# A change to a kernel

A Trainium2 kernel in raw Bass. Each change is traced through the code before it is run; then its result is given, and at the end why.

## The inputs

From the reference program:

~~~python
kernel_name = 'mk_seq_postln_d1_jaxref_r8_0adee2'
~~~

The reference program's inputs, by name, type and shape:

~~~text
L0_attn_x: float32 [4, 1024, 128]
L0_attn_Wq: float32 [128, 128]
L0_attn_Wk: float32 [128, 128]
L0_attn_Wv: float32 [128, 128]
L0_attn_Wo: float32 [128, 128]
L0_attn_Wg1: float32 [128, 8]
L0_attn_Wg2: float32 [8, 128]
L0_attn_ln_w: float32 [128]
L0_attn_ln_b: float32 [128]
L0_ffn_gate_w: float32 [128, 8]
L0_ffn_Wg: float32 [8, 128, 352]
L0_ffn_Wu: float32 [8, 128, 352]
L0_ffn_Wd: float32 [8, 352, 128]
L0_ffn_Sg: float32 [128, 176]
L0_ffn_Su: float32 [128, 176]
L0_ffn_Sd: float32 [176, 128]
~~~

## The kernel

This version passes the check below. Parts that the changes do not touch are left out, as marked.

~~~python
import math
from contextlib import ExitStack
import numpy as np
import concourse.bass as bass
from concourse import mybir
TOKENS, CH, HEADS, HD = 4096, 128, 16, 8
P = 128
H = P // 2
TILES = TOKENS // P
SEQ = 1024
BATCH_TILES = SEQ // P
EPS = 1e-5
U = 4
EXPERTS, TOP, INNER, SHARED = 8, 2, 352, 176
IC = 3
SC = 2
SLOTS = 2 * P
REGION = TOKENS + SLOTS
SLOT_TILES = (TOP * TOKENS + EXPERTS * (SLOTS - 1)) // SLOTS
DUMMY = SLOT_TILES - TOP * TOKENS // SLOTS
ROW = 132
DEST, WEIGHT = 128, 129
# ... lines 23 to 29 stand in the diff
DEVIATION_CUTS = (0, 2, 4, 6, 7, 8)
DEVIATION_LAG = 1
FINALS_ON_ACT = 6
YROWS = TOP * TOKENS + (EXPERTS + DUMMY) * SLOTS
FAR_BELOW = -3.0e38
def head_of_turned(f):
    p, r, j = f // H, f % H // 32, f % 32 // HD
    return 2 * (4 * r + j) + p
def constants():
    f = np.float32
    d = HD
    inv = (f(1.0) / np.power(f(10000.0), np.arange(0, d, 2, dtype=f) / f(d))).astype(f)
    ang = (np.arange(SEQ, dtype=f)[:, None] * inv[None, :]).astype(f).astype(np.float64)
    cos = np.concatenate([np.cos(ang), np.cos(ang)], -1)
    sin = np.concatenate([-np.sin(ang), np.sin(ang)], -1)
    tab = lambda a: np.tile(a.reshape(BATCH_TILES, P, d).transpose(1, 0, 2), (1, TOKENS // SEQ, 1)).reshape(P, TILES * d)
    row = np.arange(P)
    tri = (row[:, None] % H) <= np.arange(H)[None, :]
    own = head_of_turned(row)[:, None] == (row[None, :] // HD)
    center = 0.5 * (np.eye(P) - 1.0 / P)
    parts = {"cos": tab(cos), "sin": tab(sin), "tri": tri, "own": own, "center": center, "identity": np.eye(P),
             "countdown": np.tile(EXPERTS - np.arange(EXPERTS)[None, :], (P, 1)),
             "first": np.tile(np.arange(EXPERTS)[None, :] * REGION, (P, 1)),
             "row": np.arange(P)[:, None],
             "small": np.tile(np.array([[CH * EPS, EPS, -0.5]]), (P, 1))}
    at, n = {}, 0
    for k, a in parts.items():
        at[k] = (n, a.shape[1]); n += a.shape[1]
    return np.concatenate([np.asarray(a, f) for a in parts.values()], 1), at
def index_constants():
    p = np.arange(P)[:, None, None]
    pairs = (np.arange(TOP)[None, None, :] * TOKENS + np.arange(TILES)[None, :, None] * P + p).reshape(P, -1)
    return pairs.astype(np.int32)
def pad_rows():
    rows = np.zeros(((EXPERTS + DUMMY) * SLOTS, ROW), np.int32)
    rows[:, DEST] = TOP * TOKENS + np.arange(len(rows))
# ... lines 66 to 72 stand in the diff
    f32, f16, i32, u32 = mybir.dt.float32, mybir.dt.float16, mybir.dt.int32, mybir.dt.uint32
    ALU, ACT, AX = mybir.AluOpType, mybir.ActivationFunctionType, mybir.AxisListType
    ctx = ExitStack()
    with ctx:
        sb = lambda n, s, d=f32: ctx.enter_context(nc.sbuf_tensor(n, s, d))
        ps = lambda n, s, d=f32: ctx.enter_context(nc.psum_tensor(n, s, d))
# ... lines 79 to 86 stand in the diff
        w_gate = sb("w_gate", [P, P])
        g1T = sb("g1T", [HD, P])
        g2 = sb("g2", [HD, P])
        ln_w_b = sb("ln_w_b", [P, 2])
        wo = sb("wo", [P, P])
        wo_scaled = sb("wo_scaled", [P, P])
        ones = sb("ones", [P, P])
        ln_b_cols = sb("ln_b_cols", [P, P])
        rhs2 = sb("rhs2", [P, 2 * P])
        bias_row = sb("bias_row", [P, P])
        router_w = sb("router_w", [P, EXPERTS])
        router_w_hi = sb("router_w_hi", [P, EXPERTS], f16)
        router_w_lo = sb("router_w_lo", [P, EXPERTS], f16)
        silu_warm = sb("silu_warm", [P, 1])
        x_sb = sb("x_sb", [P, TILES, P])
        x1_rows = sb("x1_rows", [P, TILES, TOP, ROW])
        x1T = sb("x1T", [P, 2, TOKENS], f16)
# ... lines 104 to 109 left out
        v_rows = sb("v_rows", [P, KR, P])
        v_spread = sb("v_spread", [P, VR, 2, 8, 32])
        masked_energies = sb("masked_energies", [P, 2, 2, 512])
        states = sb("states", [P, 2, 2 * P])
        gate_tanh = sb("gate_tanh", [P, GR, P])
        gated_out = sb("gated_out", [P, 2, P])
        squares_out = sb("squares_out", [P, P])
        stat = sb("stat", [P, 2, 3])
        var_eps = sb("var_eps", [P, 2])
        rstd = sb("rstd", [P, 2, 2])
# ... lines 120 to 126 stand in the diff
        top_score = sb("top_score", [P, R])
        one_hot = sb("one_hot", [P, 2, TOP, R, EXPERTS])
        chosen = sb("chosen", [P, 2, R + 1, EXPERTS], f16)
# ... lines 130 to 136 stand in the diff
        pair_counts = sb("pair_counts", [P, EXPERTS])
        counts_up = sb("counts_up", [P, EXPERTS], i32)
        tiles_int = sb("tiles_int", [P, EXPERTS], i32)
        tile_sums = [sb(f"tile_sums{n}", [P, EXPERTS]) for n in range(4)]
        ended = sb("ended", [P, EXPERTS])
        ended_tiles = sb("ended_tiles", [P, EXPERTS])
        entry = sb("entry", [P, 8])
        tile_entries = sb("tile_entries", [P, 2], i32)
        tile_list = sb("tile_list", [1, 2 * P], i32)
        FFN_LOADS = 16 * (3 + 2 + IC)
        ffn_staged = sb("ffn_staged", [P, EXPERTS, 2, INNER])
        w_hi = sb("w_hi", [P, EXPERTS, 2, IC * P], f16)
        w_lo = sb("w_lo", [P, EXPERTS, 2, IC * P], f16)
# ... lines 150 to 154 left out
        shared_hi = sb("shared_hi", [P, 2, SC * P], f16)
        shared_lo = sb("shared_lo", [P, 2, SC * P], f16)
# ... lines 157 to 165 left out
        slots_T = sb("slots_T", [P, 2, 2, SLOTS], f16)
# ... lines 167 to 170 left out
        y0 = x1_flat[:, 0:TILES * P].rearrange("p (t c) -> p t c", c=P)
        y1 = x1_flat[:, TILES * P:2 * TILES * P].rearrange("p (t c) -> p t c", c=P)
        final_parts = sb("final_parts", [P, TILES, 6])
        final_mean_var = sb("final_mean_var", [P, TILES, 2])
        final_var = sb("final_var", [P, TILES])
        final_inverse = sb("final_inverse", [P, TILES])
        final_shift = sb("final_shift", [P, TILES])
        rows = nc.dram_tensor("rows", [(EXPERTS + 1) * REGION, ROW], f32).ap()
        ydram = nc.dram_tensor("ydram", [YROWS, P], f32).ap()
        b_in = ps("b_in", [P, 512])
        b_turn = ps("b_turn", [P, 1024])
        b_es = ps("b_es", [P, 2, 512])
        b_so = ps("b_so", [P, 1024])
        b_p = ps("b_p", [P, 512])
        state_before, first_half_kv = b_so[:, 384:512], b_so[:, 512:640]
        outT = b_so[:, 640:768]
        gate_ps = b_turn[:, 6 * P:7 * P]
# ... lines 188 to 194 stand in the diff
        y_ps = b_p[:, 0:SLOTS]
        up_banks = [(b_es[:, 0, :], b_es[:, 1, :], b_so[:, 0:512]), (b_turn[:, 0:512], b_turn[:, 512:], b_so[:, 512:])]
        weights_loaded = sem("weights_loaded")
        x_loaded = sem("x_loaded")
        indices_loaded = sem("indices_loaded")
        ffn_loaded = sem("ffn_loaded")
        warm_zeroed = sem("warm_zeroed")
        setup_act = sem("setup_act")
        setup_products = sem("setup_products")
        setup_dve = sem("setup_dve")
# ... lines 205 to 221 left out
        gated = sem("gated")
        bank_p_written = sem("bank_p_written")
        squares_summed = sem("squares_summed")
        var_eps_done = sem("var_eps_done")
        powers_done = sem("powers_done")
        x_biased = sem("x_biased")
        x_summed = sem("x_summed")
        x1_stats = sem("x1_stats")
        x1_moments = sem("x1_moments")
        x1_shift_done = sem("x1_shift_done")
# ... lines 232 to 245 stand in the diff
        table_made = sem("table_made")
        table_loaded = sem("table_loaded")
        fill_rows_stored = sem("fill_rows_stored")
        dummy_rows_stored = sem("dummy_rows_stored")
        shared_gate_done = sem("shared_gate_done")
        shared_up_done = sem("shared_up_done")
        shared_silu_done = sem("shared_silu_done")
        shared_hidden_done = sem("shared_hidden_done")
        shared_y_done = sem("shared_y_done")
        shared_added = sem("shared_added")
# ... lines 256 to 276 left out
        masked = [sem(f"masked{r}") for r in range(2)]
        slots_loaded = [sem(f"slots_loaded{k}") for k in range(U)]
        rows_scattered = [sem(f"rows_scattered{k}") for k in range(R)]
        yscaled = [sem(f"yscaled{k}") for k in range(U)]
        y_scattered = [sem(f"y_scattered{k}") for k in range(U)]
        results_loaded = [sem(f"results_loaded{k}") for k in range(FINALS)]
        block = ctx.enter_context(nc.Block())
        def tile(t):
            return 0 <= t < TILES
        def quad_routed(s):
            t = s - 5
            return t // R if tile(t) and t % R == R - 1 else None
        def slot_steps(eng, body, n, after, peel):
            for i in range(peel):
                for j in range(U):
                    body(i, j)
            with eng.Fori(peel, n // U) as i:
                for j in range(U):
                    body(i, j)
            for step in range(n // U * U, n + after):
                body(step // U, step % U)
        def exists(t, n=SLOT_TILES):
            return not isinstance(t, int) or 0 <= t < n
        def stage(i, j, lag):
# ... lines 301 to 303 left out
        def _(sp):
# ... lines 305 to 313 left out
            sp.dma_start(rows[EXPERTS * REGION:EXPERTS * REGION + DUMMY * SLOTS, :], pads[EXPERTS * SLOTS:, :]).then_inc(dummy_rows_stored, 16)
# ... lines 315 to 327 left out
            for t in range(XR, TILES):
# ... lines 329 to 333 left out
            for e in range(EXPERTS // 2):
                end = sp.value_load(ends[0:1, e:e + 1], min_val=0, max_val=EXPERTS * REGION)
# ... lines 336 to 339 left out
            for k in range(R):
                sp.wait_ge(rows_scattered[k], 32 * QUADS)
# ... lines 342 to 344 left out
            def load(i, j):
                t = U * i + j
                at = sp.value_load(tile_list[0:1, bass.ds(2 * t, 1)], min_val=0, max_val=EXPERTS * REGION + (DUMMY - 1) * SLOTS)
# ... lines 348 to 356 left out
            for q in range(FINALS):
                for c, dst in enumerate((y0, y1)):
# ... lines 359 to 368 left out
        def _(pe):
            pe.wait_ge(weights_loaded, 128)
            pe.wait_ge(setup_dve, 6)
# ... lines 372 to 385 left out
            def turn(t):
# ... lines 387 to 392 left out
                for j in range(4):
                    nc.tensor.transpose(b_turn[:, j * P:(j + 1) * P], q_spread[:, t % 2, j * P:(j + 1) * P], C("identity"))
                nc.tensor.transpose(b_turn[:, 4 * P:5 * P], roped[:, t % KR, P:2 * P], C("identity"))
                nc.tensor.transpose(b_turn[:, 5 * P:6 * P], roped[:, t % KR, 0:P], C("identity")).then_inc(turned, 1)
# ... lines 397 to 411 left out
            def state(t):
# ... lines 413 to 419 left out
                if t % BATCH_TILES:
                    k = (t - 1) % KR
                    nc.tensor.matmul(state_before, roped[:, k, P:2 * P], v_rows[:, k, :], start=(t % BATCH_TILES == 1), stop=True, skip_group_check=True)
                nc.tensor.matmul(first_half_kv, roped[0:H, t % KR, P:2 * P], v_rows[0:H, t % KR, :], start=True, stop=True).then_inc(states_done, 1)
            def attend(t):
                if not tile(t):
                    return
                pe.wait_ge(states_masked, t + 2 if tile(t + 1) else TILES)
                pe.wait_ge(masked[0], t + 1); pe.wait_ge(masked[1], t + 1)
                first = t % BATCH_TILES == 0
                qT = turns[:, t % TR, 5 * P:6 * P]
                if not first:
                    nc.tensor.matmul(outT, states[:, t % 2, 0:P], qT, start=True, stop=False, skip_group_check=True)
                nc.tensor.matmul(outT[:, H:P], states[:, t % 2, P:2 * P], qT[:, H:P], start=first, stop=False, skip_group_check=True)
                for b in range(2):
                    for c in range(2):
                        for a in range(4):
                            i = 2 * a + b
                            scores = masked_energies[:, t % 2, i // 4, 256 * c + H * (i % 4):256 * c + H * (i % 4) + H]
                            mm = nc.tensor.matmul(outT[32 * a:32 * a + 32, H * c:H * c + H], v_spread[:, t % VR, c, i, :], scores,
                                                  start=False, stop=(b == 1), tile_position=(0, 32 * a), skip_group_check=True)
# ... lines 441 to 456 stand in the diff
                if tile(s - 5):
                    t = s - 5
                    o = logits_ps[:, (t % R) * EXPERTS:(t % R + 1) * EXPERTS]
                    xh, xl = x1T[:, 0, t * P:(t + 1) * P], x1T[:, 1, t * P:(t + 1) * P]
# ... lines 461 to 472 stand in the diff
                if tile(s - 2):
                    pe.wait_ge(gated, s - 1)
                    last = nc.tensor.matmul(projected_out, gated_out[:, s % 2, :], rhs2[:, :], start=True, stop=True)
                last.then_inc(bank_p_written, 1)
            def shared_up(q):
                for c in range(SC):
                    if q:
                        pe.wait_ge(shared_hidden_done, 2 * q - 1 + c)
                    for gu in range(2):
# ... lines 482 to 497 left out
            def shared(q):
                if q == 0:
                    pe.wait_ge(weights_hi_done, 1); pe.wait_ge(weights_lo_done, 1)
                    pe.wait_ge(weights_padded, 4); pe.wait_ge(ffn_loaded, FFN_LOADS)
                    pe.wait_ge(masked[0], TILES); pe.wait_ge(masked[1], TILES)
                    pe.wait_ge(gate_tanh_done, TILES); pe.wait_ge(turns_copied, TILES)
                    pe.wait_ge(v_done, TILES)
                if q < QUADS:
                    pe.wait_ge(x1T_lo_done, R * q + R); pe.wait_ge(x1T_hi_done, R * q + R)
# ... lines 507 to 510 left out
            nc.tensor.matmul(b_p[:, 0:P], C("center"), wo_scaled[:, :], start=True, stop=True)
            nc.tensor.matmul(b_p[:, P:2 * P], g1T[:, :], g2[:, :], start=True, stop=True)
            nc.tensor.matmul(b_p[:, 2 * P:3 * P], ln_b_cols[:, :], wo[:, :], start=True, stop=True).then_inc(setup_products, 1)
            proj(1)
            pe.wait_ge(setup_act, 4)
            turn(0)
            proj(2)
            for s in range(LAST_STEP + 1):
# ... lines 519 to 526 left out
            for q in range(LAST_STEP + 1 - SHARED_FROM, QUADS + 1):
                shared(q)
            pe.wait_ge(table_loaded, 16)
            pe.wait_ge(shared_hidden_done, 2 * QUADS); pe.wait_ge(shared_added, QUADS)
            pe.wait_ge(weights_hi_done, 1 + EXPERTS); pe.wait_ge(weights_lo_done, 1 + EXPERTS)
            pe.wait_ge(rank_read, QUADS)
            def slot_turn(i, j, lag):
# ... lines 534 to 539 left out
                for b in range(2):
                    mm = nc.tensor.transpose(slots_T_ps[:, b * P:(b + 1) * P], slot_rows[:, k, b, 0:P], C("identity"))
# ... lines 542 to 544 left out
            def up(i, j, e):
# ... lines 546 to 571 left out
            def experts(i, j):
                t = U * i + j
                last_owner = owner[j - 1] if j else (expert_of(t - 1) if exists(t - 1) else None)
                if exists(t):
                    owner[j] = expert_of(t)
                    up(i, j, owner[j])
# ... lines 578 to 581 left out
        def _(act):
            act.dma_start(g1T[:, :], Wg1T).then_inc(weights_loaded, 16)
            act.dma_start(g2[:, :], Wg2).then_inc(weights_loaded, 16)
            act.dma_start(half[:, :], halves).then_inc(weights_loaded, 16)
# ... lines 586 to 589 left out
            nc.scalar.activation(rhs2[:, 0:P], C("center"), ACT.Copy).then_inc(setup_act, 1)
# ... lines 591 to 606 left out
            def spread_q(t):
# ... lines 608 to 612 left out
                to = bass.AP(q_spread, offset=(t % 2) * 4 * P, ap=[[2 * 4 * P, P], [32, 4], [P + HD, 4], [1, HD]])
                nc.scalar.activation(to, roped[:, t % KR, 0:P].rearrange("p (g j d) -> p g j d", g=4, j=4), ACT.Copy).then_inc(q_spread_done, 1)
# ... lines 615 to 624 left out
            def x1T_hi(t):
                if not tile(t):
                    return
                nc.scalar.activation(x1T[:, 0, t * P:(t + 1) * P], x1T_ps, ACT.Copy).then_inc(x1T_hi_done, 1)
            def squares(t):
                if not tile(t):
                    return
                if tile(t - 1):
                    act.wait_ge(squares_summed, t)
                if tile(t - 2):
                    act.wait_ge(var_eps_done, t - 1)
                nc.scalar.activation(squares_out[:, :], projected_out[:, 0:P], ACT.Square, accum_out=stat[:, t % 2, 0:1]).then_inc(squares_summed, 1)
            def normalise(t):
# ... lines 638 to 640 left out
                both = x_plus[:, t % 2, :].unsqueeze(1).broadcast_to([P, TOP, P])
                nc.scalar.activation(x1_rows[:, t, :, 0:P], both, ACT.Identity, scale=rstd[:, 1 - t % 2, 1:2], bias=x1_shift[:, t % 2:t % 2 + 1]).then_inc(x1_done, 1)
            def weigh(g):
                act.wait_ge(gap_done, g + 1)
                nc.scalar.activation(gap_tanh[:, :], gap[:, g % 2, :], ACT.Tanh, scale=0.5).then_inc(gap_tanh_done, 1)
                act.wait_ge(gap_tanh_done, g + 1)
                for c in range(TOP):
                    ins = nc.scalar.activation(x1_rows[:, R * g:R * g + R, c, WEIGHT:WEIGHT + 1], gap_tanh[:, :].unsqueeze(2), ACT.Copy,
                                               scale=(0.5, -0.5)[c], bias=0.5)
                ins.then_inc(weighed, 1)
# ... lines 651 to 656 left out
            def shared(q):
                for c in range(SC):
# ... lines 659 to 661 left out
                    elif q == 0 and c == 0:
                        act.wait_ge(attended, TILES)
# ... lines 664 to 667 left out
            nc.scalar.activation(w_gate[:, :], b_p[:, P:2 * P], ACT.Copy).then_inc(setup_act, 1)
            nc.scalar.activation(rhs2[:, P:], b_p[:, 0:P], ACT.Copy, scale=math.sqrt(CH)).then_inc(setup_act, 1)
            nc.scalar.activation(bias_row[:, :], b_p[:, 2 * P:3 * P], ACT.Copy).then_inc(setup_act, 1)
# ... lines 671 to 673 left out
            spread_q(1)
            silu_qk(2); v_copy(2)
            for s in range(LAST_STEP + 1):
                spread_q(s + 2)
                if tile(s - 2) or tile(s - 4):
                    act.wait_ge(bank_p_written, s - 1)
                x1T_hi(s - 4)
                squares(s - 2)
                if tile(s + 3):
                    silu_qk(s + 3)
# ... lines 684 to 691 stand in the diff
                    shared(s - SHARED_FROM)
            act.wait_ge(table_made, 1)
            for e in range(EXPERTS // 2, EXPERTS):
                end = act.value_load(ends[0:1, e:e + 1], min_val=0, max_val=EXPERTS * REGION)
                act.dma_start(rows[bass.ds(end, SLOTS), :], pads[e * SLOTS:(e + 1) * SLOTS, :]).then_inc(fill_rows_stored, 16)
            for q in range(LAST_STEP + 1 - SHARED_FROM, QUADS):
                shared(q)
            def slots_hi(i, j, lag):
                ok, t, k, r = stage(i, j, lag)
                if not ok:
# ... lines 702 to 734 left out
        def _(dve):
            dve.wait_ge(weights_loaded, 128)
            for a in range(2):
                nc.vector.tensor_copy(w_qkv[:, a * P:(a + 1) * P].rearrange("c (p i d) -> c p i d", p=2, d=HD),
                                      w_raw[:, a * P:(a + 1) * P].rearrange("c (i p d) -> c p i d", p=2, d=HD)).then_inc(setup_dve, 1)
            nc.vector.tensor_copy(w_qkv[:, 2 * P:], w_raw[:, 2 * P:]).then_inc(setup_dve, 1)
            nc.vector.tensor_scalar(wo_scaled[:, :], wo[:, :], ln_w_b[:, 0:1], None, ALU.mult).then_inc(setup_dve, 1)
            nc.vector.memset(ones[:, :], 1.0).then_inc(setup_dve, 1)
            dve.wait_ge(setup_dve, 5)
            nc.vector.tensor_scalar(ln_b_cols[:, :], ones[:, :], ln_w_b[:, 1:2], None, ALU.mult).then_inc(setup_dve, 1)
            def rope_cos(t):
# ... lines 746 to 751 left out
                cos = const_sb[:, CONST_AT["cos"][0] + t * HD:CONST_AT["cos"][0] + (t + 1) * HD].unsqueeze(1).broadcast_to([P, 2 * HEADS, HD])
                nc.vector.tensor_tensor(roped[:, t % KR, :].rearrange("p (h d) -> p h d", d=HD),
                                        qk[:, t % KR, :].rearrange("p (h d) -> p h d", d=HD), cos, ALU.mult).then_inc(cos_done, 1)
            def rope_add(t):
# ... lines 756 to 758 left out
                nc.vector.tensor_tensor(roped[:, t % KR, :], roped[:, t % KR, :], turned_qk[:, t % 2, :], ALU.add).then_inc(roped_done, 1)
            def mask(t, r):
# ... lines 761 to 765 left out
                tri = C("tri").unsqueeze(1).broadcast_to([P, 8, H])
                nc.vector.tensor_tensor(masked_energies[:, t % 2, r, :].rearrange("p (b n) -> p b n", n=H),
                                        b_es[:, r, :].rearrange("p (b n) -> p b n", n=H), tri, ALU.mult).then_inc(masked[r], 1)
            def mask_states(t):
# ... lines 770 to 774 left out
                if t % BATCH_TILES:
                    nc.vector.tensor_tensor(states[:, t % 2, :].rearrange("p (a n) -> p a n", a=2), b_so[:, 384:640].rearrange("p (a n) -> p a n", a=2),
                                            C("own").unsqueeze(1).broadcast_to([P, 2, P]), ALU.mult).then_inc(states_masked, 1)
                else:
                    nc.vector.tensor_tensor(states[:, t % 2, P:2 * P], first_half_kv, C("own"), ALU.mult).then_inc(states_masked, 1)
            def gate(t):
# ... lines 781 to 783 left out
                if tile(t - 2):
                    dve.wait_ge(bank_p_written, t - 1)
                nc.vector.scalar_tensor_tensor(out=gated_out[:, t % 2, :], in0=gate_tanh[:, t % GR, :], scalar=1.0, in1=outT,
                                               op0=ALU.add, op1=ALU.mult).then_inc(gated, 1)
            def add_x(t):
# ... lines 789 to 795 left out
                nc.vector.scalar_tensor_tensor(out=x_plus[:, t % 2, :], in0=projected_out[:, P:2 * P], scalar=rstd[:, t % 2, 0:1], in1=x_sb[:, t, :],
                                               op0=ALU.mult, op1=ALU.add).then_inc(x_summed, 1)
            def x1_shifted(t):
# ... lines 799 to 801 left out
                nc.vector.scalar_tensor_tensor(out=x1_shift[:, t % 2:t % 2 + 1], in0=stat[:, 1 - t % 2, 1:2], scalar=-1.0, in1=rstd[:, 1 - t % 2, 1:2],
                                               op0=ALU.mult, op1=ALU.mult).then_inc(x1_shift_done, 1)
# ... lines 804 to 811 left out
                dve.wait_ge(x1_stats, t + 1)
                nc.vector.bn_aggr(stat[:, 1 - t % 2, 1:3], moment_parts[:, t % 2, :]).then_inc(x1_moments, 1)
            def x1T_lo(t):
                if not tile(t):
                    return
                dve.wait_ge(x1T_hi_done, t + 1)
                nc.vector.tensor_tensor(x1T[:, 1, t * P:(t + 1) * P], x1T_ps, x1T[:, 0, t * P:(t + 1) * P], ALU.subtract).then_inc(x1T_lo_done, 1)
            link = [0]
            def route(ins):
# ... lines 821 to 855 stand in the diff
                dve.wait_ge(shared_y_done, q + 1)
                nc.vector.tensor_tensor(x_sb[:, R * q:R * q + R, :], shared_y[q % 2].rearrange("p (t c) -> p t c", t=R), x1_rows[:, R * q:R * q + R, 0, 0:P],
                                        ALU.add).then_inc(shared_added, 1)
            def shared(q):
                if q == 0:
                    dve.wait_ge(attended, TILES); dve.wait_ge(x1_done, TILES - 1)
                for c in range(SC if q < QUADS else 0):
                    dve.wait_ge(shared_up_done, 2 * q + c + 1); dve.wait_ge(shared_silu_done, 2 * q + c + 1)
                    if q >= 2 and c == 0:
                        dve.wait_ge(shared_y_done, q - 1)
                    nc.vector.tensor_tensor(shared_hidden_T[:, q % 2, c, :], shared_silu_T[:, q % 2, c, :],
                                            shared_up_banks[2 + c], ALU.mult).then_inc(shared_hidden_done, 1)
                if q:
                    shared_add(q - 1)
            table_link = [0]
            def table():
                def chain(ins):
# ... lines 873 to 879 stand in the diff
                chain(nc.vector.tensor_scalar(tiles_int[:, :], counts_up[:, :], SLOTS.bit_length() - 1, None, ALU.logical_shift_right))
                chain(nc.vector.tensor_copy(tile_sums[0][:, :], tiles_int[:, :]))
                for n in range(3):
                    d = 1 << n
                    nc.vector.tensor_copy(tile_sums[n + 1][:, 0:d], tile_sums[n][:, 0:d]).then_inc(table_step, 1)
                    table_link[0] += 1
                    chain(nc.vector.tensor_tensor(tile_sums[n + 1][:, d:], tile_sums[n][:, d:], tile_sums[n][:, 0:EXPERTS - d], ALU.add))
                chain(nc.vector.tensor_scalar(ended[:, :], tile_sums[3][:, :], C("row"), None, ALU.is_le))
                chain(nc.vector.tensor_tensor(ended_tiles[:, :], ended[:, :], tile_sums[0][:, :], ALU.mult))
                chain(nc.vector.tensor_reduce(entry[:, 0:1], ended[:, :], AX.X, ALU.add))
                chain(nc.vector.tensor_reduce(entry[:, 1:2], ended_tiles[:, :], AX.X, ALU.add))
                chain(nc.vector.tensor_tensor(entry[:, 2:3], C("row"), entry[:, 1:2], ALU.subtract))
                chain(nc.vector.tensor_scalar(entry[:, 3:4], entry[:, 2:3], float(SLOTS), None, ALU.mult))
                chain(nc.vector.tensor_scalar(entry[:, 4:5], entry[:, 0:1], float(REGION), None, ALU.mult))
                chain(nc.vector.tensor_tensor(entry[:, 5:6], entry[:, 3:4], entry[:, 4:5], ALU.add))
                chain(nc.vector.tensor_scalar(entry[:, 6:7], entry[:, 0:1], float(EXPERTS - 1), None, ALU.min))
                nc.vector.tensor_copy(tile_entries[:, :], entry[:, 5:7]).then_inc(table_made, 1)
# ... lines 897 to 907 stand in the diff
            nc.vector.memset(shared_lo[:, :, SHARED:], 0.0).then_inc(weights_padded, 1)
            dve.wait_ge(indices_loaded, 16); dve.wait_ge(setup_pool, 4)
            nc.vector.tensor_copy(x1_rows[:, :, :, DEST:DEST + 1].bitcast(i32), destinations[:, :].rearrange("p (t c) -> p t c", c=TOP).unsqueeze(3)).then_inc(destinations_set, 1)
            for s in range(LAST_STEP + 1):
                mask_states(s)
                rope_add(s + 2)
                for r in range(2):
                    mask(s, r)
# ... lines 916 to 925 stand in the diff
                gate(s - 1)
                if s == LAST_STEP:
                    table()
                if s >= SHARED_FROM:
                    shared(s - SHARED_FROM)
            for q in range(LAST_STEP + 1 - SHARED_FROM, QUADS + 1):
                shared(q)
            def evac(i, j, lag):
                ok, t, k, r = stage(i, j, lag)
# ... lines 935 to 942 left out
            def hidden(i, j, c):
# ... lines 944 to 947 left out
                ins = nc.vector.tensor_tensor(hidden_T[:, j % 2, c, :], silu_gate[:, j % 2, c, :], up_banks[j % 2][c][:, SLOTS:], ALU.mult)
# ... lines 949 to 956 left out
            def final_scale(n):
                cols = slice(FT * DEVIATION_CUTS[n], FT * DEVIATION_CUTS[n + 1])
                dve.wait_ge(final_recip, n + 1)
                if DEVIATION_CUTS[n] >= FINALS_ON_ACT:
                    for t in range(FT * DEVIATION_CUTS[n], FT * DEVIATION_CUTS[n + 1]):
                        nc.vector.tensor_scalar(x_sb[:, t, :], x_sb[:, t, :], final_mean_var[:, t, 0:1], final_inverse[:, t:t + 1],
                                                ALU.subtract, ALU.mult).then_inc(last_normalised, 1)
                    return
                nc.vector.scalar_tensor_tensor(out=final_shift[:, cols], in0=final_mean_var[:, cols, 0], scalar=-1.0, in1=final_inverse[:, cols],
                                               op0=ALU.mult, op1=ALU.mult).then_inc(final_rstd, 1)
            for q in range(FINALS):
# ... lines 968 to 970 left out
                else:
                    dve.wait_ge(results_loaded[0], 32)
                    nc.vector.tensor_tensor(x_sb[:, a:b, :], x_sb[:, a:b, :], y0[:, a:b, :], ALU.add).then_inc(first_half_added, 1)
                    dve.wait_ge(first_half_added, 1)
                nc.vector.tensor_tensor(x_sb[:, a:b, :], x_sb[:, a:b, :], y1[:, a:b, :], ALU.add).then_inc(second_added, 1)
# ... lines 976 to 985 left out
        def _(pool):
# ... lines 987 to 992 left out
            def rope_sin(t):
# ... lines 994 to 999 left out
                sin = sin.unsqueeze(1).broadcast_to([P, 2 * HEADS, 2, HD // 2])
                swapped = bass.AP(qk, offset=(t % KR) * 2 * P + HD // 2, ap=[[KR * 2 * P, P], [HD, 2 * HEADS], [-(HD // 2), 2], [1, HD // 2]])
                nc.gpsimd.tensor_tensor(turned_qk[:, t % 2, :].rearrange("p (h s d) -> p h s d", s=2, d=HD // 2), swapped, sin, ALU.mult).then_inc(sin_done, 1)
            def powers(s):
                if not (tile(s - 2) or tile(s - 3)):
                    return
                if tile(s - 2):
                    pool.wait_ge(squares_summed, s - 1)
# ... lines 1008 to 1011 left out
                small = C("small")
                nc.gpsimd.tensor_tensor(var_eps[:, :], bass.AP(stat, offset=3 * (s % 2), ap=[[6, P], [2, 2]]), small[:, 0:2], ALU.add).then_inc(var_eps_done, 1)
                pool.wait_ge(var_eps_done, s - 1)
                nc.gpsimd.tensor_tensor(rstd[:, s % 2, :], var_eps[:, :], small[:, 2:3].broadcast_to([P, 2]), ALU.pow).then_inc(powers_done, 1)
# ... lines 1016 to 1020 left out
            def bias(g):
                if g == 0:
                    pool.wait_ge(x_loaded, 64); pool.wait_ge(setup_act, 4)
                xq = x_sb[:, R * g:R * g + R, :]
                nc.gpsimd.tensor_tensor(xq, xq, bias_row[:, :].unsqueeze(1).broadcast_to([P, R, P]), ALU.add).then_inc(x_biased, 1)
# ... lines 1026 to 1033 left out
            ready = []
            for s in range(LAST_STEP + 1):
                first = ready.pop(0) if ready else None
                if first is not None:
                    scatter(first, 0)
                powers(s)
                if first is not None:
                    scatter(first, 1)
                rope_sin(s + 3)
                if s % R == 0 and tile(s):
# ... lines 1044 to 1051 stand in the diff
                pool.wait_ge(table_made, 1); pool.wait_ge(yscaled[j], n)
                for b in range(2):
                    nc.gpsimd.indirect_dma_start(out=ydram, out_offset=bass.IndirectOffsetOnAxis(ap=slot_meta[:, j, b, 0:1].bitcast(u32), axis=0),
                                                 in_=scaled_y[:, j, b, :], in_offset=None).then_inc(y_scattered[j], 16)
            with pool.Fori(1, SLOT_TILES // U + 1) as n:
                for j in range(U):
                    scatter_results(j, n)
            for j in range(SLOT_TILES % U):
                scatter_results(j, SLOT_TILES // U + 1)
            def inverse_deviation(n):
                cols, small = slice(FT * DEVIATION_CUTS[n], FT * DEVIATION_CUTS[n + 1]), C("small")
                width = FT * (DEVIATION_CUTS[n + 1] - DEVIATION_CUTS[n])
                pool.wait_ge(final_moments, FT * DEVIATION_CUTS[n + 1])
                nc.gpsimd.tensor_tensor(final_var[:, cols], final_mean_var[:, cols, 1],
                                        small[:, 1:2].broadcast_to([P, width]), ALU.add).then_inc(final_var_eps, 1)
                pool.wait_ge(final_var_eps, n + 1)
                nc.gpsimd.tensor_tensor(final_inverse[:, cols], final_var[:, cols], small[:, 2:3].broadcast_to([P, width]), ALU.pow).then_inc(final_recip, 1)
            for q in range(1, FINALS):
                a, b = FT * q, FT * (q + 1)
                pool.wait_ge(results_loaded[q], 32)
                nc.gpsimd.tensor_tensor(x_sb[:, a:b, :], x_sb[:, a:b, :], y0[:, a:b, :], ALU.add).then_inc(first_added, 1)
# ... lines 1073 to 1077 left out
def kernel(**inputs):
# ... lines 1079 to 1085 left out
    data = dict(
        x=x, xT=x.T, Wqkv=_np.concatenate([a("Wq"), a("Wk"), a("Wv")], 1), Wg1T=a("Wg1").T, Wg2=a("Wg2"), Wo=a("Wo"),
# ... lines 1088 to 1100 left out
~~~

## The check

Each version is built for the chip and then run in the instruction-level simulator with its race detector on. The run must end, and the outputs must be finite and agree with the reference within bounds. A version can fail by a data race, a semaphore race, a deadlock, NaN or inf, wrong values, a read of memory that it has not written, or a refusal by the build. The simulator fills memory that was never written with NaN and refuses most reads of bytes that still belong to an earlier tile.

## Change 1, to the kernel above

~~~diff
--- before.py
+++ after.py
@@ -23,7 +23,8 @@
 R = 4
 QUADS = TILES // R
 XR, KR, TR, VR, GR = 4, 4, 3, 5, 3
-LAST_STEP = TILES + 5
+SECOND_LAG, RANK_LAG = 1, 2
+LAST_STEP = TILES + 4 + RANK_LAG
 SHARED_FROM = TILES + 1
 SPLIT_FROM = 10
 FINALS, FT = 8, TILES // 8
@@ -66,7 +67,8 @@
     return rows.view(np.float32)
 def half_constants():
     r = np.arange(P)
-    return np.concatenate([np.eye(P), r[:, None] < r[None, :], np.ones((P, P))], 1).astype(np.float16)
+    first = np.where(r[:, None] == 0, np.arange(EXPERTS)[None, :] * REGION, 0)
+    return np.concatenate([r[:, None] < r[None, :], np.ones((P, P)), first], 1).astype(np.float16)
 _, CONST_AT = constants()
 CONST_W = sum(w for _, w in CONST_AT.values())
 def build(nc, x, xT, Wqkv, Wg1T, Wg2, Wo, ln, gate_w, Wg, Wu, Wd, Sgu, Sd, consts, halves, indices, pads, out):
@@ -79,8 +81,8 @@
         sem = lambda n: ctx.enter_context(nc.semaphore(n))
         const_sb = sb("const_sb", [P, CONST_W])
         C = lambda k: const_sb[:, CONST_AT[k][0]:CONST_AT[k][0] + CONST_AT[k][1]]
-        half = sb("half", [P, 3 * P], f16)
-        earlier_tokens, all_ones = half[:, P:2 * P], half[:, 2 * P:]
+        half = sb("half", [P, 2 * P + EXPERTS], f16)
+        earlier_tokens, all_ones, first_places = half[:, 0:P], half[:, P:2 * P], half[:, 2 * P:]
         destinations = sb("destinations", [P, TOP * TILES], i32)
         w_raw = sb("w_raw", [P, 3 * P])
         w_qkv = sb("w_qkv", [P, 3 * P])
@@ -120,7 +122,6 @@
         x1_shift = sb("x1_shift", [P, 2])
         x_plus = sb("x_plus", [P, 2, P])
         moment_parts = sb("moment_parts", [P, 2, 6])
-        logits = sb("logits", [P, R, EXPERTS])
         rest_logits = sb("rest_logits", [P, R, EXPERTS])
         top_logits = sb("top_logits", [P, TOP, R])
         is_top = sb("is_top", [P, R, EXPERTS])
@@ -130,7 +131,6 @@
         gap = sb("gap", [P, 2, R])
         gap_tanh = sb("gap_tanh", [P, R])
         base = sb("base", [P, EXPERTS])
-        expert_places = sb("expert_places", [P, R, EXPERTS])
         picked_places = sb("picked_places", [P, TOP, R, EXPERTS])
         place = sb("place", [P, QUADS, TOP, R], u32)
         ends = sb("ends", [P, EXPERTS], i32)
@@ -188,7 +188,9 @@
         projected_out = b_p[:, 0:2 * P]
         x1T_ps = b_p[:, 2 * P:3 * P]
         logits_ps = b_p[:, 3 * P:3 * P + R * EXPERTS]
-        rank_ps = b_p[:, 3 * P + R * EXPERTS:3 * P + (2 * R + 1) * EXPERTS]
+        rank_ps = b_p[:, 3 * P + R * EXPERTS:3 * P + 2 * R * EXPERTS]
+        ends_ps = b_p[:, 3 * P + 2 * R * EXPERTS:3 * P + (2 * R + 1) * EXPERTS]
+        countdown_ps = b_p[:, 3 * P + (2 * R + 1) * EXPERTS:3 * P + (2 * R + 2) * EXPERTS]
         shared_up_banks = [b_es[:, 0, :], b_es[:, 1, :], b_turn[:, 0:512], b_turn[:, 512:]]
         shared_y = [b_in[:, :], b_so[:, 0:512]]
         slots_T_ps = b_in[:, 0:SLOTS]
@@ -232,14 +234,15 @@
         x1_done = sem("x1_done")
         x1T_hi_done = sem("x1T_hi_done")
         x1T_lo_done = sem("x1T_lo_done")
-        logits_copied = sem("logits_copied")
+        logits_read = sem("logits_read")
+        marks_summed = sem("marks_summed")
+        countdown_set = sem("countdown_set")
         route_step = sem("route_step")
         choice_marked = sem("choice_marked")
         gap_done = sem("gap_done")
         gap_tanh_done = sem("gap_tanh_done")
         weighed = sem("weighed")
         rank_read = sem("rank_read")
-        base_set = sem("base_set")
         placed = sem("placed")
         destinations_set = sem("destinations_set")
         table_step = sem("table_step")
@@ -441,16 +444,16 @@
                 mm.then_inc(attended, 1)
             def bank_p(s):
                 routed = quad_routed(s - 1)
-                if not (tile(s - 2) or tile(s - 5) or routed is not None):
+                if not (tile(s - 2) or tile(s - 5) or quad_routed(s - RANK_LAG) is not None):
                     return
                 if tile(s - 3):
                     pe.wait_ge(x_summed, s - 2)
                 if tile(s - 5):
                     pe.wait_ge(x1T_hi_done, s - 4); pe.wait_ge(x1T_lo_done, s - 4)
                 if routed is not None:
-                    pe.wait_ge(logits_copied, routed + 1)
-                if quad_routed(s - 2) is not None:
-                    pe.wait_ge(rank_read, quad_routed(s - 2) + 1)
+                    pe.wait_ge(logits_read, routed + 1)
+                if quad_routed(s - RANK_LAG - 1) is not None:
+                    pe.wait_ge(rank_read, quad_routed(s - RANK_LAG - 1) + 1)
                 last = None
                 if s == 5:
                     pe.wait_ge(setup_dve, 9)
@@ -461,12 +464,23 @@
                     nc.tensor.matmul(o, xh, router_w_hi[:, :], start=True, stop=False)
                     nc.tensor.matmul(o, xl, router_w_hi[:, :], start=False, stop=False)
                     last = nc.tensor.matmul(o, xh, router_w_lo[:, :], start=False, stop=True)
-                if routed is not None:
-                    pe.wait_ge(choice_marked, routed + 1)
-                    marks = chosen[:, routed % 2, :, :].rearrange("p t e -> p (t e)")
+                ranked = quad_routed(s - RANK_LAG)
+                if ranked is not None:
+                    pe.wait_ge(choice_marked, ranked + 1)
+                    if ranked:
+                        pe.wait_ge(marks_summed, ranked)
+                    marks = chosen[:, ranked % 2, 0:R, :].rearrange("p t e -> p (t e)")
+                    earlier_marks = chosen[:, ranked % 2, R:, :].broadcast_to([P, R, EXPERTS])
                     nc.tensor.matmul(rank_ps, earlier_tokens, marks, start=True, stop=True)
-                    for d in range(1, R + 1):
-                        last = nc.tensor.matmul(rank_ps[:, d * EXPERTS:], all_ones, marks[:, 0:(R + 1 - d) * EXPERTS], start=False, stop=True, skip_group_check=True)
+                    for d in range(1, R):
+                        nc.tensor.matmul(rank_ps[:, d * EXPERTS:], all_ones, marks[:, 0:(R - d) * EXPERTS], start=False, stop=True, skip_group_check=True)
+                    ranks = rank_ps.rearrange("p (t e) -> p t e", e=EXPERTS)
+                    nc.tensor.matmul(ranks, all_ones, first_places.unsqueeze(1).broadcast_to([P, R, EXPERTS]), start=False, stop=True, skip_group_check=True)
+                    last = nc.tensor.matmul(ranks, all_ones, earlier_marks, start=False, stop=True, skip_group_check=True)
+                    if ranked == QUADS - 1:
+                        for t in range(R + 1):
+                            nc.tensor.matmul(ends_ps, all_ones, chosen[:, ranked % 2, t, :], start=(t == 0), stop=False)
+                        last = nc.tensor.matmul(ends_ps, all_ones, first_places, start=False, stop=True)
                 if tile(s - 4):
                     pe.wait_ge(x1_done, s - 3)
                     last = nc.tensor.transpose(x1T_ps, x1_rows[:, s - 4, 0, 0:P], C("identity"))
@@ -684,8 +698,8 @@
                     v_copy(s + 3)
                 turns_copy(s + 1)
                 normalise(s - 3)
-                if quad_routed(s) is not None:
-                    weigh(quad_routed(s))
+                if quad_routed(s - RANK_LAG + 1) is not None:
+                    weigh(quad_routed(s - RANK_LAG + 1))
                 if s >= SPLIT_FROM and (s - SPLIT_FROM) % 2 == 0 and (s - SPLIT_FROM) // 2 <= EXPERTS:
                     split((s - SPLIT_FROM) // 2 - 1)
                 if s >= SHARED_FROM:
@@ -821,35 +835,40 @@
                 link[0] += 1
                 ins.then_inc(route_step, 1)
                 dve.wait_ge(route_step, link[0])
-            def choose(g):
+            wide = lambda a: a.unsqueeze(2).broadcast_to([P, R, EXPERTS])
+            countdown = countdown_ps.unsqueeze(1).broadcast_to([P, R, EXPERTS])
+            logits = logits_ps.rearrange("p (t e) -> p t e", e=EXPERTS)
+            def choose_first(g):
                 dve.wait_ge(bank_p_written, R * g + R - 1 + 5 - 1)
-                nc.vector.tensor_copy(logits[:, :, :].rearrange("p t e -> p (t e)"), logits_ps).then_inc(logits_copied, 1)
-                dve.wait_ge(logits_copied, g + 1)
-                wide = lambda a: a.unsqueeze(2).broadcast_to([P, R, EXPERTS])
-                countdown = C("countdown").unsqueeze(1).broadcast_to([P, R, EXPERTS])
-                for c, scores in enumerate((logits, rest_logits)):
-                    pick = one_hot[:, g % 2, c, :, :]
-                    route(nc.vector.tensor_reduce(top_logits[:, c, :], scores[:, :, :], AX.X, ALU.max))
-                    route(nc.vector.tensor_tensor(is_top[:, :, :], scores[:, :, :], wide(top_logits[:, c, :]), ALU.is_equal))
-                    route(nc.vector.tensor_tensor(is_top[:, :, :], is_top[:, :, :], countdown, ALU.mult))
-                    route(nc.vector.tensor_reduce(top_score[:, :], is_top[:, :, :], AX.X, ALU.max))
-                    route(nc.vector.tensor_tensor(pick, countdown, wide(top_score[:, :]), ALU.is_equal))
-                    if c == 0:
-                        route(nc.vector.scalar_tensor_tensor(out=rest_logits[:, :, :], in0=pick, scalar=FAR_BELOW, in1=logits[:, :, :],
-                                                             op0=ALU.mult, op1=ALU.add))
+                route(nc.vector.tensor_reduce(top_logits[:, 0, :], logits, AX.X, ALU.max))
+                route(nc.vector.tensor_tensor(is_top[:, :, :], logits, wide(top_logits[:, 0, :]), ALU.is_equal))
+                route(nc.vector.tensor_tensor(is_top[:, :, :], is_top[:, :, :], countdown, ALU.mult))
+                route(nc.vector.tensor_reduce(top_score[:, :], is_top[:, :, :], AX.X, ALU.max))
+                route(nc.vector.tensor_tensor(one_hot[:, g % 2, 0, :, :], countdown, wide(top_score[:, :]), ALU.is_equal))
+                nc.vector.scalar_tensor_tensor(out=rest_logits[:, :, :], in0=one_hot[:, g % 2, 0, :, :], scalar=FAR_BELOW, in1=logits,
+                                               op0=ALU.mult, op1=ALU.add).then_inc(logits_read, 1)
+            def choose_second(g):
+                dve.wait_ge(logits_read, g + 1)
+                route(nc.vector.tensor_reduce(top_logits[:, 1, :], rest_logits[:, :, :], AX.X, ALU.max))
+                route(nc.vector.tensor_tensor(is_top[:, :, :], rest_logits[:, :, :], wide(top_logits[:, 1, :]), ALU.is_equal))
+                route(nc.vector.tensor_tensor(is_top[:, :, :], is_top[:, :, :], countdown, ALU.mult))
+                route(nc.vector.tensor_reduce(top_score[:, :], is_top[:, :, :], AX.X, ALU.max))
+                route(nc.vector.tensor_tensor(one_hot[:, g % 2, 1, :, :], countdown, wide(top_score[:, :]), ALU.is_equal))
+            def mark(g):
+                nc.vector.tensor_tensor(chosen[:, g % 2, 0:R, :], one_hot[:, g % 2, 0, :, :], one_hot[:, g % 2, 1, :, :], ALU.add).then_inc(choice_marked, 1)
                 if g >= 2:
                     dve.wait_ge(gap_tanh_done, g - 1)
                 nc.vector.tensor_tensor(gap[:, g % 2, :], top_logits[:, 0, :], top_logits[:, 1, :], ALU.subtract).then_inc(gap_done, 1)
-                nc.vector.tensor_tensor(chosen[:, g % 2, 0:R, :], one_hot[:, g % 2, 0, :, :], one_hot[:, g % 2, 1, :, :], ALU.add).then_inc(choice_marked, 1)
+                if g < QUADS - 1:
+                    dve.wait_ge(choice_marked, g + 1)
+                    with nc.allow_low_precision("whole numbers up to 32, exact in either type"):
+                        nc.vector.tensor_reduce(chosen[:, 1 - g % 2, R, :], chosen[:, g % 2, :, :].rearrange("p t e -> p e t"), AX.X, ALU.add).then_inc(marks_summed, 1)
             def locate(g):
-                dve.wait_ge(bank_p_written, R * g + R - 1 + 5)
-                ranks = rank_ps[:, 0:R * EXPERTS].rearrange("p (t e) -> p t e", e=EXPERTS)
-                if g:
-                    dve.wait_ge(rank_read, g)
-                route(nc.vector.tensor_tensor(expert_places[:, :, :], ranks, base[:, :].unsqueeze(1).broadcast_to([P, R, EXPERTS]), ALU.add))
-                nc.vector.tensor_tensor(base[:, :], rank_ps[:, R * EXPERTS:], base[:, :], ALU.add).then_inc(rank_read, 1)
-                route(nc.vector.tensor_tensor(picked_places[:, :, :, :], one_hot[:, g % 2, :, :, :],
-                                              expert_places[:, :, :].unsqueeze(1).broadcast_to([P, TOP, R, EXPERTS]), ALU.mult))
+                dve.wait_ge(bank_p_written, R * g + R - 1 + 5 + RANK_LAG - 1)
+                nc.vector.tensor_tensor(picked_places[:, :, :, :], one_hot[:, g % 2, :, :, :],
+                                        rank_ps.rearrange("p (t e) -> p t e", e=EXPERTS).unsqueeze(1).broadcast_to([P, TOP, R, EXPERTS]),
+                                        ALU.mult).then_inc(rank_read, 1)
+                dve.wait_ge(rank_read, g + 1)
                 with nc.allow_low_precision("whole numbers below 2^24, exact in either type"):
                     nc.vector.tensor_reduce(place[:, g, :, :], picked_places[:, :, :, :], AX.X, ALU.add).then_inc(placed, 1)
             def shared_add(q):
@@ -873,7 +892,8 @@
                     table_link[0] += 1
                     ins.then_inc(table_step, 1)
                     dve.wait_ge(table_step, table_link[0])
-                dve.wait_ge(rank_read, QUADS)
+                dve.wait_ge(bank_p_written, LAST_STEP - 1)
+                chain(nc.vector.tensor_copy(base[:, :], ends_ps))
                 nc.vector.tensor_copy(ends[:, :], base[:, :]).then_inc(table_made, 1)
                 chain(nc.vector.tensor_tensor(pair_counts[:, :], base[:, :], C("first"), ALU.subtract))
                 chain(nc.vector.tensor_scalar(counts_up[:, :], pair_counts[:, :], float(SLOTS - 1), None, ALU.add))
@@ -897,11 +917,12 @@
             for t in range(2):
                 rope_cos(t); rope_add(t)
             rope_cos(2)
-            nc.vector.tensor_copy(base[:, :], C("first")).then_inc(base_set, 1)
+            dve.wait_ge(setup_act, 4)
+            nc.vector.tensor_copy(countdown_ps, C("countdown")).then_inc(countdown_set, 1)
             nc.vector.tensor_copy(router_w_hi[:, :], router_w[:, :]).then_inc(setup_dve, 1)
-            dve.wait_ge(setup_dve, 7); dve.wait_ge(base_set, 1)
+            dve.wait_ge(setup_dve, 7); dve.wait_ge(countdown_set, 1)
             nc.vector.tensor_tensor(router_w_lo[:, :], router_w[:, :], router_w_hi[:, :], ALU.subtract).then_inc(setup_dve, 1)
-            nc.vector.memset(chosen[:, :, R, :], 0.0).then_inc(setup_dve, 1)
+            nc.vector.memset(chosen[:, :, :, :], 0.0).then_inc(setup_dve, 1)
             nc.vector.memset(w_hi_rows[:, :, INNER:], 0.0).then_inc(weights_padded, 1)
             nc.vector.memset(w_lo_rows[:, :, INNER:], 0.0).then_inc(weights_padded, 1)
             nc.vector.memset(shared_hi[:, :, SHARED:], 0.0).then_inc(weights_padded, 1)
@@ -916,10 +937,14 @@
                 add_x(s - 2)
                 x1_shifted(s - 3)
                 x_stats(s - 2)
-                if quad_routed(s - 1) is not None:
-                    locate(quad_routed(s - 1))
+                if quad_routed(s - RANK_LAG) is not None:
+                    locate(quad_routed(s - RANK_LAG))
                 if quad_routed(s) is not None:
-                    choose(quad_routed(s))
+                    choose_first(quad_routed(s))
+                if quad_routed(s - SECOND_LAG) is not None:
+                    choose_second(quad_routed(s - SECOND_LAG))
+                if quad_routed(s - RANK_LAG + 1) is not None:
+                    mark(quad_routed(s - RANK_LAG + 1))
                 x1T_lo(s - 4)
                 x_moments(s - 2)
                 rope_cos(s + 3)
@@ -1044,8 +1069,8 @@
                     bias(s // R)
                 if s > SPLIT_FROM and (s - SPLIT_FROM) % 2 == 1 and (s - SPLIT_FROM) // 2 <= EXPERTS:
                     split((s - SPLIT_FROM) // 2 - 1)
-                if quad_routed(s - 1) is not None:
-                    ready += range(R * quad_routed(s - 1), R * quad_routed(s - 1) + R)
+                if quad_routed(s - RANK_LAG) is not None:
+                    ready += range(R * quad_routed(s - RANK_LAG), R * quad_routed(s - RANK_LAG) + R)
             for t in ready:
                 scatter(t, 0); scatter(t, 1)
             def scatter_results(j, n):
~~~

### Trace

1. The hunks in order.
 - Constants: `SECOND_LAG, RANK_LAG = 1, 2`; `LAST_STEP = TILES + 4 + RANK_LAG`, which is 38 (it was 37).
 - `half_constants`: the identity goes and `first` arrives. `half` becomes [P, 264] f16, with views `earlier_tokens`, `all_ones`, `first_places`.
 - SBUF `logits` and `expert_places` are removed.
 - PSUM `b_p`: `rank_ps` shrinks; `ends_ps` and `countdown_ps` are new.
 - Semaphores: `logits_read`, `marks_summed`, `countdown_set` are new; `logits_copied`, `base_set` go.
 - PE `bank_p`: a new early-return test, new waits, ranks at lag 2, and an end sum.
 - ACT: `weigh` moves to lag 1.
 - DVE: `choose` becomes `choose_first`, `choose_second`, `mark`; `locate` and `table` wait on other counts; setup writes `countdown_ps` and clears all of `chosen`; calls move in the loop.
 - Pool: `ready` is filled at lag 2.

2. Constants. REGION is 4096 + 256 = 4352, and the largest `first` entry is 7·4352 = 30464 = 256·119, which f16 holds exactly. Only row 0 is non-zero, so `all_ones` times `first_places` gives the base in every partition. The width is 128 + 128 + 8 = 264, matching the `half` tile. Whether any left-out line used the old identity at columns 0:P cannot be seen; the printed transposes use `C("identity")`.

3. PSUM layout. Logits take columns 384–415, ranks 416–447, ends 448–455, countdown 456–463. All fit the 512 fp32 columns of one bank. Does a `start=True` matmul destroy `countdown_ps`? The Trainium skill's PSUM page says that such a matmul clears bits over the bank and leaves data it does not write, so the countdown survives.

4. The countdown write. DVE waits `setup_act` 4; the four printed increments are the two `rhs2` writes, `w_gate` and `bias_row`, so ACT's reads of the setup products have finished. PE next writes `b_p` at s=2, after `pe.wait_ge(gated, s - 1)`, and `gate(0)` follows the countdown copy on DVE, which also waits `countdown_set`. Ordered.

5. Operands of the new DVE instructions. Could one take two PSUM tensors? `logits` is paired with SBUF `top_logits`, `is_top` with `countdown`, `countdown` with `top_score`, `one_hot` with `logits`, and `one_hot` with `rank_ps`. Each has one PSUM input.

6. Bank sharing between the DVE reads and PE. `choose_first(g)` runs at s=4g+8 and waits 4g+7 = s−1, the value that `bank_p(s)` posts. For g=0, s=8 and the wait is 7. `bank_p(s+1)` waits for x1T_lo through tile s−4 (`pe.wait_ge(x1T_lo_done, s - 4)` at its own s), which DVE issues after all three routing calls of loop s. `choose_second(0)` at s=9 reads only the countdown from PSUM. It sits after `add_x(7)`, which consumes the projection of `bank_p(9)`, and `bank_p(10)` waits for x1T_lo of tile 5, issued later in loop 9. PE is held off on both sides.

7. Overwriting logits and ranks. `bank_p(4g+9)` waits `logits_read` g+1 before new logits, and `choose_first` increments it on its last read. `bank_p(4g+11)` waits `rank_read` g+1, while the next rank write is at 4g+14. For g=0 these are steps 9, 11 and 14. No slot is overtaken.

8. The running marks. `mark(g)` writes `chosen[:, 1 - g % 2, R, :]`. PE's last reader of that half is ranking g−1 at s=4g+6, and `locate(g-1)` waits on that `bank_p` before `mark(g)` at 4g+9. Does the next reduce see the previous row R? Between the two, `choose_second` waits on `route_step` from later DVE instructions, and that queue is strict FIFO. Row R for g=0 is zero from the memset. PE waits `marks_summed` ≥ ranked, and `mark` posts it for g=0..6, so ranking 7 needs 7 and gets 7.

9. Rank arithmetic. The first rank matmul has `start=True`; the later ones add on set bits: earlier tiles of the quad, the base, and earlier quads' counts. The end sum starts afresh with `start=(t == 0)`, with ranks already complete. Values come out as before.

10. Count of `bank_p_written`. It is incremented once per `bank_p` call that does not return early. The test is now `if not (tile(s - 2) or tile(s - 5) or quad_routed(s - RANK_LAG) is not None): return`. At s=0 and 1 it returns. At s=2 the count becomes 1, and through s=36 (tile(31) holds in `tile(s - 5)`) each step adds one, so after s=36 the count is 35.

11. Step s=37. `tile(35)` is false and `tile(32)` is false. `quad_routed(35)` has t=30, and 30 % 4 is 2, so it is None. The call returns with no increment. The old test used `routed`, which at s=37 is `quad_routed(36)` = 7, so the old code did post here.

12. Step s=38. `quad_routed(36)` has t=31 and gives 7, so ranking 7 runs. `choice_marked` 8 comes from `mark(7)` at DVE s=37, and that chain needs only count 35 (`choose_first(7)`: 28+3+5−1). The final increment takes the count to 36.

13. The waiter. At s=38 DVE calls `locate(7)`: `dve.wait_ge(bank_p_written, R * g + R - 1 + 5 + RANK_LAG - 1)` = 28+3+5+1 = 37. Is another increment of this semaphore available? The printed one is `last.then_inc(bank_p_written, 1)`, once per non-returning call, and the loop has s=38 as its last step. The count stops at 36. Earlier quads are unaffected: `locate(6)` at s=34 waits 33, posted by `bank_p(34)`.

14. What follows. DVE stays in `locate(7)`, so `table`'s own wait for `LAST_STEP - 1` = 37 is not reached, and `table_made` and later `shared_hidden_done` never arrive. PE then stops in the shared expert, ACT at `act.wait_ge(table_made, 1)`, and Pool on `placed` or `table_made`.

15. Remaining places. `weigh(g)` on ACT at 4g+9 waits `gap_done` g+1, posted by `mark(g)` at the same step without needing ACT's weigh of that quad. Pool's `ready` shift matches `locate`'s lag.

16. Weighing. The layout, operands, bank ordering and rank values close. The missing post at s=37 is certain on every schedule: 36 increments against a wait for 37. The forecast is a hang at the last quad's `locate`, before any output is produced.

Verdict before the run: it deadlocks (chance of passing: 4 in 100).

### Result

The version failed with a data race.

~~~text
PsumBankConflict: PSUM bank conflict (core 0): DVE READ(b_p) and the earlier Activation READ(b_p) both use PSUM bank 7, partitions 0-31, and nothing orders them: the earlier instruction is Activation instruction #359 and engine DVE is only synchronized with Activation instructions through #358.
Prior Instruction I-5382 : ACT Activation wait:S[bank_p_written]>=33 out=[dt.float16@x1T_set+3840:[[8192, 128], [1, 128]]] in=[dt.float32@b_p_set+256:[[512, 128], [1, 128]], 0, 1, 0] func=ActivationFunctionType.Copy  update:S[x1T_hi_done]++1
Current Instruction I-7039 : DVE TensorTensor wait:S[bank_p_written]>=33 out=[dt.float32@picked_places_set:[[64, 128], [1, 64]]] in=[dt.float32@one_hot_set:[[128, 128], [1, 64]], dt.float32@b_p_set+416:[[512, 128], [0, 2], [1, 32]]] op=AluOpType.mult  update:S[rank_read]++1
~~~

## Trying a fix

ACT's read of `x1T_ps` (offset 256, wait 33) is `x1T_hi(30)` at s=34: its output offset 3840 is tile 30. DVE's read of `rank_ps` (offset 416, wait 33) is `locate(6)`, also at s=34. Both waits cover only PE's write. In earlier steps `add_x(s - 2)` probably orders DVE behind ACT's squares through left-out waits; at s=34 `tile(32)` is false. `RANK_LAG` 2 moved `locate(6)` there from s=33. A repair can make `locate` wait for that step's hi copy; count R*g + R + 1 + RANK_LAG is 31 for quad 6, and quad 7 needs the cap TILES. Steps 10 to 13 also hold: `bank_p(37)` posts nothing, so `locate(7)` and `table` ask for 37 where `bank_p(38)` makes 36. Capping both waits at LAST_STEP - 2 cures that.

~~~diff
--- before.py
+++ after.py
@@ -865,5 +865,6 @@
                         nc.vector.tensor_reduce(chosen[:, 1 - g % 2, R, :], chosen[:, g % 2, :, :].rearrange("p t e -> p e t"), AX.X, ALU.add).then_inc(marks_summed, 1)
             def locate(g):
-                dve.wait_ge(bank_p_written, R * g + R - 1 + 5 + RANK_LAG - 1)
+                dve.wait_ge(bank_p_written, min(R * g + R - 1 + 5 + RANK_LAG - 1, LAST_STEP - 2))
+                dve.wait_ge(x1T_hi_done, min(R * g + R + 1 + RANK_LAG, TILES))
                 nc.vector.tensor_tensor(picked_places[:, :, :, :], one_hot[:, g % 2, :, :, :],
                                         rank_ps.rearrange("p (t e) -> p t e", e=EXPERTS).unsqueeze(1).broadcast_to([P, TOP, R, EXPERTS]),
@@ -893,5 +894,5 @@
                     ins.then_inc(table_step, 1)
                     dve.wait_ge(table_step, table_link[0])
-                dve.wait_ge(bank_p_written, LAST_STEP - 1)
+                dve.wait_ge(bank_p_written, LAST_STEP - 2)
                 chain(nc.vector.tensor_copy(base[:, :], ends_ps))
                 nc.vector.tensor_copy(ends[:, :], base[:, :]).then_inc(table_made, 1)
~~~

`locate(6)` now follows `x1T_hi(30)`, while `bank_p(35)` waits for `rank_read` 7 before ACT's next read. The hi copy needs only count 33, so the new wait closes no cycle. The last ranking posts 36, which both capped waits accept. PE's skipped logits wait at s=37 is covered by `choice_marked` 8. The remaining risk lies in left-out lines: another wait on the old count, or the order of the PE loop's shared work. Chance of passing: 84 in 100.

The patched version passed the check.

The run confirms that the two edits together pass; the patched version was not run on a chip. Neither edit was tested alone, and no run showed the count fault. The patch cures the race with a real wait and fits the count to the posts. It gives up only the overlap of `locate(6)` with the hi copy, and RANK_LAG stays 2. The left-out waits behind `add_x` were guessed at. For quad 6 the patch does not rest on them, since there is no `squares(32)`. For quads 0 to 5 the order of `locate` behind ACT's `squares(s - 2)` still does, because the hi copy comes before that square and the new wait does not cover it.

## Why change 1 failed

The deciding rule is in the Trainium skill's PSUM page: ScalarE and VectorE may not touch one bank and quadrant together, reads included. There the chip raises `PSUM_COLLISION` and readers mostly get wrong data, so an actual overlap would do harm (not run).

Before the change `locate(6)` ran at s=33, where a chain through Pool was still alive. ACT issues its square after `x1T_hi(s - 4)`, `powers(s)` waits for `squares_summed` under `if tile(s - 2)`, and `add_x(s - 2)` uses the `rstd` that it makes, likely behind a left-out wait. `x1T_lo(30)`, which also waits for the copy, comes after `locate` in the step.

The second fault has its own rule: a wait for at least a count can pass only if the increments posted add up to that count, and a call that returns early posts none. Before the change quad 7 was ranked at s=37, so that step did post.

The trace in hindsight. Step 6 is where the check falls short. Its conclusion "PE is held off on both sides" holds, but it never sets DVE against ACT, though `x1T_hi` and `squares` read the same bank. It put numbers only to `choose_first` at s=8 and `choose_second(0)` at s=9, where `add_x(7)` still exists, and tried neither `locate` nor a tail step. The printed `if tile(s - 2):` guard in `powers`, tried at s=34, with `x1T_lo(s - 4)` called after `locate`, shows the gap.

Steps 10 to 13 recount correctly. That second fault stands in the failing code by its arithmetic, but no run showed it, because the race at s=34 comes first. The patched version lacks it: both waits are capped at `LAST_STEP - 2`, which is 36. Step 16's claim that the bank ordering closes is false, and its forecast of a hang missed the fault that comes first. Step 13's remark that earlier quads are unaffected holds for counts only.

To carry over. When a change moves a PSUM read to a later pipeline step, pair it with every other engine's access to the same quadrants of that bank, reads included, and retry the ordering chain in the tail steps where `tile(...)` guards drop its links.
